# A change to a kernel

A Trainium2 kernel in raw Bass. Each change is traced through the code before it is run; then its result is given, and at the end why.

## The inputs

From the reference program:

~~~python
kernel_name = 'mk_perceiver_d2_seqx_r8_5a59be'
~~~

The reference program's inputs, by name, type and shape:

~~~text
x: float32 [16, 64, 256]
ctx_512: float32 [16, 1601, 64]
L0_xattn_Wq: float32 [2048, 256]
L0_xattn_w_kc_q: float32 [16, 128, 192]
L0_xattn_w_kc_kv: float32 [16, 128, 64]
L0_xattn_W_qr: float32 [16, 192, 64]
L0_xattn_W_kr: float32 [16, 64, 64]
L0_xattn_Wo: float32 [256, 2048]
L0_attn_W_q: float32 [256, 256]
L0_attn_W_k: float32 [256, 256]
L0_attn_W_v: float32 [256, 256]
L0_attn_W_o: float32 [256, 256]
L0_ffn_gate_w: float32 [16, 256]
L0_ffn_w_gate: float32 [16, 256, 176]
L0_ffn_w_up: float32 [16, 256, 176]
L0_ffn_w_down: float32 [16, 176, 256]
L0_ffn_sw_gate: float32 [256, 352]
L0_ffn_sw_up: float32 [256, 352]
L0_ffn_sw_down: float32 [352, 256]
L1_xattn_Wq: float32 [256, 256]
L1_xattn_Wkv_expand: float32 [512, 64]
L1_xattn_Wout: float32 [256, 256]
L1_attn_ln_w: float32 [256]
L1_attn_ln_b: float32 [256]
L1_attn_Wk: float32 [256, 256]
L1_attn_Wv: float32 [256, 256]
L1_attn_Wr: float32 [256, 256]
L1_attn_Wo: float32 [256, 256]
L1_attn_mix_k: float32 [256]
L1_attn_mix_v: float32 [256]
L1_attn_mix_r: float32 [256]
L1_attn_time_decay: float32 [256]
L1_attn_current_token_weight: float32 [256]
L1_ffn_gate_w: float32 [64, 256]
L1_ffn_gu_w: float32 [64, 128, 256]
L1_ffn_dp_w: float32 [64, 256, 64]
L1_ffn_sh_gate_w: float32 [64, 256]
L1_ffn_sh_up_w: float32 [64, 256]
L1_ffn_sh_down_w: float32 [256, 64]
L1_ffn_sh_gate1_w: float32 [1, 256]
~~~

## The kernel

This version passes the check below. Parts that the changes do not touch are left out, as marked.

~~~python
from contextlib import ExitStack
import concourse.bass as bass
from concourse import mybir
F32 = mybir.dt.float32
F32R = mybir.dt.float32r
BF16 = mybir.dt.bfloat16
ALU = mybir.AluOpType
ACT = mybir.ActivationFunctionType
AX = mybir.AxisListType
P = 128
BATCH, SEQ, HID = 16, 64, 256
TOK = BATCH * SEQ
TILES = TOK // P
HC = HID // P
BLK = 512
EPS = 1e-5
NEG = -1.0e30
HEADS = 16
# ... lines 19 to 39 left out
    def link(ins):
        n[0] += 1
        ins.then_inc(sem, 1)
        eng.wait_ge(sem, n[0])
    return link
def layernorm(nc, sems, name, X, ident, outs, affine=None, s_affine=None, twice=False, loads=None, x_load=None):
    with ExitStack() as ctx:
# ... lines 47 to 52 left out
        psT = [ctx.enter_context(nc.psum_tensor(f"{name}_psT{i}", [P, BLK], F32)) for i in range(4)]
        s_dve, s_var, s_sd, s_xn, s_tr, s_hi, s_lo = (
            sem(n) for n in ("dve", "var", "sd", "xn", "tr", "hi", "lo"))
        with nc.Block() as block:
# ... lines 57 to 61 left out
            def _(dve):
                link = chain(dve, s_dve)
                def normalise(n, x, signal):
# ... lines 65 to 72 left out
                    dve.tensor_scalar(var[:, :], mv[:, :, 1], EPS, None, ALU.add).then_inc(s_var, 1)
                    dve.wait_ge(s_sd, n + 1)
                    link(dve.reciprocal(r0[:, :], sd[:, :]))
                    link(dve.tensor_tensor(t0[:, :], r0[:, :], r0[:, :], ALU.mult))
                    link(dve.tensor_tensor(t0[:, :], t0[:, :], var[:, :], ALU.mult))
                    link(dve.tensor_scalar(t0[:, :], t0[:, :], -0.5, 1.5, ALU.mult, ALU.add))
                    link(dve.tensor_tensor(rstd[:, :], r0[:, :], t0[:, :], ALU.mult))
                    for t in range(TILES):
                        last = dve.tensor_scalar(xn[:, t, :], x[:, t, :], mv[:, t, 0:1], rstd[:, t:t + 1],
                                                 ALU.subtract, ALU.mult)
# ... lines 83 to 85 left out
                if twice:
                    link(normalise(0, X, False))
                    link(dve.tensor_tensor(X[:, :, :], X[:, :, :], xn[:, :, :], ALU.add))
                    normalise(1, xn, True)
                else:
                    normalise(0, X, True)
                if affine is not None:
                    dve.wait_ge(s_affine, 16)
                for g in range(4):
                    c, half = g % 2, g // 2
                    cols = slice(half * BLK, half * BLK + BLK)
                    if len(outs) == 2:
                        dve.wait_ge(s_hi, g + 1)
                        dve.tensor_tensor(outs[1][:, c, cols], psT[g][:, :], outs[0][:, c, cols].bitcast(F32),
                                          ALU.subtract).then_inc(s_lo, 1)
                    elif g % 2:
                        dve.wait_ge(s_tr, g + 1)
                        if affine is None:
                            dve.tensor_copy(outs[0][:, c, cols], psT[g][:, :]).then_inc(s_lo, 1)
                        else:
                            w, b = affine
                            dve.tensor_scalar(outs[0][:, c, cols], psT[g][:, :], w[:, c:c + 1], b[:, c:c + 1],
                                              ALU.mult, ALU.add).then_inc(s_lo, 1)
            @block.tensor
            def _(pe):
                for g in range(4):
                    c, half = g % 2, g // 2
                    for j in range(4):
# ... lines 114 to 116 left out
                        last = pe.transpose(psT[g][:, j * P:(j + 1) * P], xn[:, t, c * P:(c + 1) * P], ident[:, :])
                    last.then_inc(s_tr, 1)
            @block.scalar
            def _(act):
# ... lines 121 to 125 left out
                for g in range(4):
                    c, half = g % 2, g // 2
                    cols = slice(half * BLK, half * BLK + BLK)
                    if len(outs) == 2:
                        act.wait_ge(s_tr, g + 1)
                        act.activation(outs[0][:, c, cols], psT[g][:, :], ACT.Copy).then_inc(s_hi, 1)
                    elif g % 2 == 0:
                        act.wait_ge(s_tr, g + 1)
                        if affine is None:
                            act.activation(outs[0][:, c, cols], psT[g][:, :], ACT.Copy).then_inc(s_hi, 1)
                        else:
                            w, b = affine
                            act.activation(outs[0][:, c, cols], psT[g][:, :], ACT.Identity,
# ... lines 139 to 143 left out
def make_rope(nc, sems, ctx, raw, s_raw, cosN, sinN, KV):
# ... lines 145 to 148 left out
    def piece(pool, b, bk, u):
# ... lines 150 to 155 left out
        pool.tensor_tensor(ta, raw[:, k0:k1, :], c, ALU.mult).then_inc(s_prod, 1)
        pool.tensor_tensor(tb[:, :, 0:H], raw[:, k0:k1, H:DC], s[:, :, 0:H], ALU.mult).then_inc(s_prod, 1)
        pool.tensor_tensor(tb[:, :, H:DC], raw[:, k0:k1, 0:H], s[:, :, H:DC], ALU.mult).then_inc(s_prod, 1)
        pool.wait_ge(s_prod, (b * 7 + u) * 3 + 3)
        pool.tensor_tensor(KV[bk % 4][:, k0:k1, :], ta, tb, ALU.add).then_inc(s_rope, 1)
# ... lines 161 to 256 left out
def latent_attention(nc, sems, X, xnT, ident, Md, V, src, raw, s_raw, KV, rope, s_rope):
    with ExitStack() as ctx:
        sb = lambda n, s, d=F32: ctx.enter_context(nc.sbuf_tensor("la_" + n, s, d))
        sem = lambda n: sems("la_" + n)
        ps = lambda n, w: ctx.enter_context(nc.psum_tensor("la_" + n, [P, w], F32))
# ... lines 262 to 274 left out
        psT = [ps(f"psT{i}", BLK) for i in range(3)]
        psV = [ps(f"psV{i}", BLK) for i in range(2)]
        psM = ps("psM", BLK)
        (s_sA, s_sB, s_mxA, s_mxB, s_m, s_mT, s_mrow, s_tp, s_ex, s_add, s_part, s_sum, s_sm,
         s_pv, s_rs, s_ctx, s_msc, s_mhi, s_mlo, s_zero) = (
            sem(n) for n in ("sA", "sB", "mxA", "mxB", "m", "mT", "mrow", "tp", "ex", "add", "part", "sum",
# ... lines 281 to 289 left out
        def place(kt):
            return kt if kt < 4 else 4 if kt == KT - 1 else kt + 2
# ... lines 292 to 300 left out
        def rows(kt):
            return KLAST if kt == KT - 1 else P
        def tiles(g):
            return range(2 * g, min(2 * g + 2, KT))
        def k_round(pe, slot, g):
            for j, kt in enumerate(range(8 * g, min(8 * g + 8, KT), 2)):
                n = rows(kt)
                last = pe.transpose(psM[:, j * P:j * P + n], KV[slot][0:n, kt:kt + 2, :].rearrange("p t d -> p (t d)"),
# ... lines 309 to 352 left out
        def exponents(pe, n, pt, g):
# ... lines 354 to 361 left out
            for j, kt in enumerate(tiles(g)):
                m = rows(kt)
                o = psT[g % 3][0:m, j * QP:(j + 1) * QP]
                pe.matmul(o, KThi[bb][:, kt * P:kt * P + m], queries(pt, 0, 4), start=True, stop=False)
                last = pe.matmul(o, KTlo[bb][:, kt * P:kt * P + m], Qm[pt % 2][:, :], start=False, stop=True)
            last.then_inc(s_tp, 1)
        def values(pe, quad, pt, kslot, kts):
# ... lines 369 to 372 left out
            for kt in kts:
                n = rows(kt)
                for k in range(2):
                    last = pe.matmul(psV[pt // 2 % 2][64 * k:64 * k + 64, 0:QP], KV[kslot][0:n, kt, :],
                                     PT[(pt + k) % 4][0:n, place(kt), :], start=(kt == 0), stop=(kt == KT - 1))
# ... lines 378 to 408 left out
        with nc.Block() as block:
# ... lines 410 to 419 left out
            def _(pool):
                def partial(n, pt):
# ... lines 422 to 425 left out
                    pool.tensor_tensor(part[:, :, :], p[:, 6:10, :], p[:, 10:14, :], ALU.add).then_inc(s_add, 1)
                    pool.wait_ge(s_add, 2 * n + 1)
                    pool.tensor_tensor(part[:, 0:2, :], part[:, 0:2, :], part[:, 2:4, :], ALU.add).then_inc(s_add, 1)
                    pool.wait_ge(s_add, 2 * n + 2)
                    pool.tensor_tensor(p[:, PARTIAL, :], part[:, 0, :], part[:, 1, :], ALU.add).then_inc(s_part, 1)
# ... lines 431 to 444 left out
            def _(pe):
# ... lines 446 to 459 left out
                def step(i, pt, last):
# ... lines 461 to 486 left out
                for pt in range(PB):
                    step(0, pt, False)
                with pe.Fori(1, TURNS - 1) as i:
                    for pt in range(PB):
                        step(i, pt, False)
                for pt in range(PB):
                    step(TURNS - 1, pt, True)
# ... lines 494 to 497 left out
            def _(act):
# ... lines 499 to 522 left out
                def exps(n, pt, quad, g):
# ... lines 524 to 529 left out
                    act.activation(PT[pt % 4][0:m, place(kts[0]):place(kts[0]) + len(kts), :].rearrange("p t q -> p (t q)"),
                                   psT[g % 3][0:m, 0:QP * len(kts)], ACT.Exp).then_inc(s_ex, 1)
# ... lines 532 to 556 left out
            def _(dve):
# ... lines 558 to 593 left out
                def maximum_a(n, k):
                    dve.wait_ge(s_sA, n * 2 + k + 1)
                    dve.tensor_reduce(nm[:, k, 0:1], psS[:, 0:KA], AX.X, ALU.max, negate=True).then_inc(s_mxA, 1)
                def maximum_b(n, k):
                    U = n * 2 + k
                    dve.wait_ge(s_sB, U + 1)
                    dve.tensor_reduce(nm[:, k, 1:2], psS[:, 0:KB], AX.X, ALU.max, negate=True).then_inc(s_mxB, 1)
# ... lines 601 to 604 left out
                def sum_tiles(n, pt, quad):
# ... lines 606 to 609 left out
                    dve.tensor_reduce(sums[pt % 2][:, :], PT[pt % 4][:, 0:6, :].rearrange("p t q -> p q t"),
                                      AX.X, ALU.add).then_inc(s_sum, 1)
                def quotient(quad, b, qq, half):
# ... lines 613 to 618 left out
                    dve.tensor_tensor(ctx_all[:, h:h + 2, bass.ds(b, 1), :].rearrange("p j b s -> p j (b s)"),
                                      psV[qq][:, q].rearrange("p (j s) -> p j s", j=2),
                                      rsum[:, q].rearrange("p (j s) -> p j s", j=2), ALU.mult).then_inc(s_ctx, 1)
# ... lines 622 to 625 left out
                def turn(i, last, steps):
                    for pt in steps:
# ... lines 628 to 649 left out
        s_o, s_x = sem("o"), sem("x")
        psO = [psS, psM]
        with nc.Block() as block:
            @block.tensor
            def _(pe):
                for t in range(TILES):
# ... lines 656 to 661 left out
                    last.then_inc(s_o, 1)
            @block.vector
            def _(dve):
                for t in range(TILES):
                    dve.wait_ge(s_o, t + 1)
                    dve.tensor_tensor(X[:, t, :], X[:, t, :], psO[t % 2][:, 0:HID], ALU.add).then_inc(s_x, 1)
def head_attention(nc, sems, name, X, qin, ident, wq, s_w, mask_value, keys, values, out_w):
    shared = values is None
    with ExitStack() as ctx:
        sb = lambda n, s, d=F32: ctx.enter_context(nc.sbuf_tensor(f"{name}_{n}", s, d))
        sem = lambda n: sems(f"{name}_{n}")
        ps = lambda n: ctx.enter_context(nc.psum_tensor(f"{name}_{n}", [P, BLK], F32))
# ... lines 674 to 685 left out
        E = [sb(f"E{i}", [P, HEADS, SEQ]) for i in range(2)]
        mx, sm, rs = (sb(n, [P, HEADS]) for n in ("mx", "sm", "rs"))
        if shared:
            v = sb("v", [P, TILES, HID])
            pbar = sb("pbar", [P, 2, SEQ])
            pbT = sb("pbT", [P, P])
            blockmask = sb("blockmask", [P, P])
# ... lines 693 to 700 left out
        psT = [ps("psT0"), ps("psT1")]
        s_pool, s_c2, s_z, s_p, s_pe, s_kb, s_kbp, s_s, s_dch, s_D, s_E, s_rs, s_En, s_free = (
            sem(n) for n in ("pool", "c2", "z", "p", "pe", "kb", "kbp", "s", "dch", "D", "E", "rs", "En", "free"))
        s_a, s_ae, s_b, s_be, s_o, s_oe, s_f, s_fe = (sem(n) for n in ("a", "ae", "b", "be", "o", "oe", "f", "fe"))
        s_D2 = sem("D2")
        NV = TILES if shared else BATCH // 2
        def steps(T):
            return [(k, T - k) for k in range(5) if 0 <= T - k < TILES]
        with nc.Block() as block:
            @block.gpsimd
            def _(pool):
# ... lines 712 to 714 left out
                if shared:
                    link(pool.memset(blockmask[:, :], 0.0))
                    for k in range(2):
                        link(pool.memset(blockmask[64 * k:64 * k + 64, 64 * k:64 * k + 64], 1.0))
# ... lines 719 to 729 left out
                for blk in range(2):
                    pool.wait_ge(s_pe, 4 + 2 * (blk + 1))
                    for b in range(8 * blk + 1, 8 * blk + 8, 2):
                        for c in range(HC):
                            last = pool.tensor_tensor(
                                kblk[:, c, b, :, :],
                                kT[:, c, b * SEQ:(b + 1) * SEQ].unsqueeze(1).broadcast_to([P, HPC, SEQ]),
                                headmask[:, :].unsqueeze(2).broadcast_to([P, HPC, SEQ]), ALU.mult)
                        last.then_inc(s_kbp, 1)
                for T in range(TILES):
                    pool.wait_ge(s_rs, T + 1)
                    e = E[T % 2]
                    pool.tensor_tensor(e[:, :, :], e[:, :, :], rs[:, :].unsqueeze(2).broadcast_to([P, HEADS, SEQ]),
                                       ALU.mult).then_inc(s_En, 1)
            @block.tensor
            def _(pe):
# ... lines 746 to 763 left out
                for g in range(NV):
                    o = bank()
                    if shared:
# ... lines 767 to 776 left out
                    n += 1
                pe.wait_ge(s_pe, n)
                pe.wait_ge(s_c2, 1)
                pe.wait_ge(s_z, 1 if shared else 2)
                def tail(k, T):
                    if k == 1 and shared:
                        pe.wait_ge(s_a, T + 1)
                        if T:
                            pe.wait_ge(s_ae, T)
                        pe.transpose(psT[0][:, 0:P], pbar[:, :, :].rearrange("p a k -> p (a k)"),
                                     ident[:, :]).then_inc(s_b, 1)
                    elif k == 1:
                        pe.wait_ge(s_En, T + 1)
                        for g in range(2):
                            if T:
                                pe.wait_ge(s_ae, 2 * T - 1 + g)
                            for j in range(4):
                                last = pe.transpose(psT[g][:, j * P:(j + 1) * P],
                                                    E[T % 2][:, 8 * g + 2 * j:8 * g + 2 * j + 2, :].rearrange(
                                                        "p h k -> p (h k)"), ident[:, :])
                            last.then_inc(s_b, 1)
                    elif k == 2 and shared:
                        pe.wait_ge(s_ae, T + 1)
                        if T:
                            pe.wait_ge(s_oe, T)
                        for c in range(HC):
                            last = pe.matmul(psT[1][:, c * P:(c + 1) * P], v[:, T, c * P:(c + 1) * P], pbT[:, :],
                                             start=True, stop=True)
                        last.then_inc(s_o, 1)
                    elif k == 2:
                        pe.wait_ge(s_ae, 2 * T + 2)
                        if T:
                            pe.wait_ge(s_o, T)
                        if T >= 2:
                            pe.wait_ge(s_fe, T - 1)
                        for p in range(PAIRS):
                            for bb in range(2):
                                last = pe.matmul(psP[0][64 * bb:64 * bb + 64, 32 * p:32 * p + 32],
                                                 AT[:, p, 64 * bb:64 * bb + 64],
                                                 vblk[:, 2 * T + bb, p, :, :].rearrange("p a d -> p (a d)"),
                                                 start=True, stop=True)
                        last.then_inc(s_be, 1)
                    elif k == 3 and not shared:
                        pe.wait_ge(s_o, T + 1)
                        if T:
                            pe.wait_ge(s_oe, T)
                        for c in range(HC):
                            last = pe.transpose(psP[1][:, c * P:(c + 1) * P], Os[:, c * P:(c + 1) * P], ident[:, :])
                        last.then_inc(s_D2, 1)
                        pe.wait_ge(s_oe, T + 1)
                        pe.wait_ge(s_o, min(T + 2, TILES))
                        if T:
                            pe.wait_ge(s_fe, T)
                        for c in range(HC):
                            last = pe.matmul(psP[0][:, HID:2 * HID], oT[:, c, :], out_w[:, c, :],
                                             start=(c == 0), stop=(c == HC - 1))
                        last.then_inc(s_f, 1)
                    elif k == 3:
                        pe.wait_ge(s_oe, T + 1)
                        if T:
                            pe.wait_ge(s_fe, T)
                        for c in range(HC):
                            last = pe.matmul(psP[0][:, 0:HID], oT[:, c, :], out_w[:, c, :],
                                             start=(c == 0), stop=(c == HC - 1))
                        last.then_inc(s_f, 1)
                def scores(T):
                    pe.wait_ge(s_kb, T + 1)
                    pe.wait_ge(s_kbp, T + 1)
                    if T >= 2:
                        pe.wait_ge(s_D, T - 1)
                    for c in range(HC):
                        for bb in range(2):
                            pe.matmul(psS[T % 2][c][64 * bb:64 * bb + 64, :], identb[:, 64 * bb:64 * bb + 64],
                                      causal[:, :, :].rearrange("p h k -> p (h k)"), start=True, stop=False)
                        for bb in range(2):
                            b = 2 * T + bb
                            last = pe.matmul(psS[T % 2][c][64 * bb:64 * bb + 64, :],
                                             qT[:, c, b * SEQ:(b + 1) * SEQ],
                                             kblk[:, c, b, :, :].rearrange("p h k -> p (h k)"),
                                             start=False, stop=True)
# ... lines 857 to 866 stand in the diff
                n = 0
                for dst in (qT, kT):
                    for blk in range(2):
                        for oc in range(HC):
                            act.wait_ge(s_p, n + 1)
                            act.activation(dst[:, oc, blk * BLK:(blk + 1) * BLK], psP[n % 2][:, :],
                                           ACT.Copy).then_inc(s_pe, 1)
                            n += 1
                if not shared:
                    act.wait_ge(s_z, 2)
                for g in range(NV):
                    act.wait_ge(s_p, n + 1)
                    if shared:
                        act.activation(v[:, g, :], psP[n % 2][:, 0:HID], ACT.Copy).then_inc(s_pe, 1)
                    else:
                        for half in range(2):
                            src_ = psP[n % 2][64 * half:64 * half + 64, :].rearrange(
                                "p (b j a d) -> p b j a d", b=2, j=PAIRS, a=2)
                            for bb in range(2):
                                last = act.activation(vblk[64 * half:64 * half + 64, 2 * g + bb, :, half, :],
                                                      src_[:, bb, :, half, :], ACT.Copy)
# ... lines 888 to 894 stand in the diff
                                if shared:
                                    act.wait_ge(s_a, T - 1)
                                else:
                                    act.wait_ge(s_b, 2 * T - 2)
                            act.activation(E[T % 2][:, :, :], D[T % 2][:, :, :], ACT.Exp, scale=scale).then_inc(s_E, 1)
                        elif k == 1 and not shared:
                            if T:
                                act.wait_ge(s_be, T)
                            for g in range(2):
                                act.wait_ge(s_b, 2 * T + g + 1)
                                act.activation(AT[:, 4 * g:4 * g + 4, :].rearrange("p j q -> p (j q)"), psT[g][:, :],
                                               ACT.Copy).then_inc(s_ae, 1)
                        elif k == 2 and shared:
                            act.wait_ge(s_o, T + 1)
                            if T:
                                act.wait_ge(s_f, T)
                            act.activation(oT[:, :, :].rearrange("p c t -> p (c t)"), psT[1][:, 0:HID],
                                           ACT.Copy).then_inc(s_oe, 1)
                        elif k == 2:
                            act.wait_ge(s_be, T + 1)
                            if T:
                                act.wait_ge(s_D2, T)
                            act.activation(Os[:, :], psP[0][:, 0:HID], ACT.Copy).then_inc(s_o, 1)
            @block.vector
            def _(dve):
                link = chain(dve, s_dch)
                dve.tensor_copy(identb[:, :], ident[:, :]).then_inc(s_z, 1)
                dve.wait_ge(s_c2, 1)
                for blk in range(2):
                    dve.wait_ge(s_pe, 4 + 2 * (blk + 1))
                    for b in range(8 * blk, 8 * blk + 8, 2):
                        for c in range(HC):
                            last = dve.tensor_tensor(
                                kblk[:, c, b, :, :],
                                kT[:, c, b * SEQ:(b + 1) * SEQ].unsqueeze(1).broadcast_to([P, HPC, SEQ]),
                                headmask[:, :].unsqueeze(2).broadcast_to([P, HPC, SEQ]), ALU.mult)
                        last.then_inc(s_kb, 1)
                for step in range(TILES + 4):
                    for k, T in steps(step):
                        if k == 0:
                            s3 = [psS[T % 2][c][:, :].rearrange("p (h k) -> p h k", h=HPC) for c in range(HC)]
                            dve.wait_ge(s_s, T + 1)
                            for c in range(HC):
                                last = dve.tensor_reduce(mx[:, c * HPC:(c + 1) * HPC], s3[c], AX.X, ALU.max)
                            link(last)
                            if T >= 2:
                                dve.wait_ge(s_E, T - 1)
                            for c in range(HC):
                                last = dve.tensor_tensor(D[T % 2][:, c * HPC:(c + 1) * HPC, :], s3[c],
# ... lines 944 to 965 stand in the diff
                                if T:
                                    dve.wait_ge(s_f, T)
                                dve.tensor_copy(oT[:, :, :].rearrange("p c t -> p (c t)"),
                                                psP[1][:, 0:HID]).then_inc(s_oe, 1)
# ... lines 970 to 981 stand in the diff
        sem = lambda n: sems(f"{name}_{n}")
        ps = lambda n: ctx.enter_context(nc.psum_tensor(f"{name}_{n}", [P, BLK], F32))
        EW = router.shape[-1]
        SW = 6 * P
        WW = SW + P
        Wraw = [sb(f"Wraw{i}", [P, WW]) for i in range(2)]
        Whi = [sb(f"Whi{i}", [P, WW], F32R) for i in range(2)]
        Wlo = [sb(f"Wlo{i}", [P, SW], F32R) for i in range(2)]
        rw = sb("rw", [P, HC, EW])
        rhi, rlo = sb("rhi", [P, HC, EW], F32R), sb("rlo", [P, HC, EW], F32R)
        L = sb("L", [P, TILES, EW])
        m8 = sb("m8", [P, TILES, 8])
        gt, eq, cum, rst, ex = (sb(n, [P, TILES, E]) for n in ("gt", "eq", "cum", "rst", "ex"))
        need, ssum, rsum, sg = (sb(n, [P, TILES]) for n in ("need", "ssum", "rsum", "sg"))
        cmb = [sb(f"cmb{i}", [P, TILES, P]) for i in range(2 if gated else 1)]
        cT = [sb(f"cT{i}", [P, TOK], F32R) for i in range(2 if gated else 1)]
        a = [sb(f"a{i}", [P, BLK]) for i in range(2)]
        t = sb("t", [P, BLK])
        h = [sb(f"h{i}", [P, BLK]) for i in range(2)]
        hhi = [sb(f"hhi{i}", [P, BLK], F32R) for i in range(2)]
        hlo = [sb(f"hlo{i}", [P, BLK], F32R) for i in range(2)]
        yT = sb("yT", [P, HC, TOK])
        acc = [[ps(f"acc{o}{b}") for b in range(2)] for o in range(HC)]
        psG = [ps("psG0"), ps("psG1")]
        psU, psC = ps("psU"), ps("psC")
        s_wr = [sem(f"wr{i}") for i in range(2)]
        (s_r, s_rs, s_l, s_le, s_dch, s_z, s_e, s_c, s_ct, s_cte, s_whi, s_wlo, s_g, s_u, s_cc, s_a, s_t, s_h, s_hhi,
         s_hlo, s_d, s_y, s_ye, s_yv, s_tr, s_x) = (
            sem(n) for n in ("r", "rs", "l", "le", "dch", "z", "e", "c", "ct", "cte", "whi", "wlo", "g", "u", "cc",
                             "a", "t", "h", "hhi", "hlo", "d", "y", "ye", "yv", "tr", "x"))
        NC = len(cT)
        LAST = NT - 1
        def tiles(eng, body):
            for j in range(3):
                body(j, j % 2)
            with eng.Fori(1, (NT - 3) // 2) as i:
                body(2 * i + 1, 1)
                body(2 * i + 2, 0)
            body(LAST - 1, 1)
            body(LAST, 0)
        with nc.Block() as block:
            @block.sync
            def _(sp):
                sp.dma_start(rw[:], router).then_inc(s_r, 16)
                def load(j, slot):
                    if not isinstance(j, int) or j >= 2:
                        sp.wait_ge(s_wlo, j - 1)
                    sp.dma_start(Wraw[slot][:, :], stream[j]).then_inc(s_wr[slot], 16)
                tiles(sp, load)
                if out is not None:
                    view = out.rearrange("(t p) h -> p t h", p=P)
                    for T in range(TILES):
                        sp.wait_ge(s_x, T + 1)
                        sp.dma_start(view[:, T, :], X[:, T, :]).then_inc(s_out, 16)
                    sp.wait_ge(s_out, 16 * TILES)
            @block.gpsimd
            def _(pool):
                pool.memset(rst[:, :, :], 1.0).then_inc(s_z, 1)
                for c in cmb:
                    pool.memset(c[:, :, :], 0.0).then_inc(s_z, 1)
                pool.wait_ge(s_z, 1 + NC)
                pool.memset(rst[:, :, 0:1], 0.0).then_inc(s_z, 1)
                if not gated:
                    pool.memset(cmb[0][:, :, E:E + 1], 1.0).then_inc(s_z, 1)
                def split_lo(j, slot):
                    pool.wait_ge(s_whi, j + 1)
                    pool.tensor_tensor(Wlo[slot][:, :], Wraw[slot][:, 0:SW], Whi[slot][:, 0:SW].bitcast(F32),
                                       ALU.subtract).then_inc(s_wlo, 1)
                def tile(j, slot):
                    for blk in range(2):
                        r = 2 * j + blk
                        pool.wait_ge(s_hhi, r + 1)
                        pool.tensor_tensor(hlo[blk][:, :], h[blk][:, :], hhi[blk][:, :].bitcast(F32),
                                           ALU.subtract).then_inc(s_hlo, 1)
                        if blk == 0 and not (isinstance(j, int) and j == LAST):
                            split_lo(j + 1, 1 - slot)
                split_lo(0, 0)
                tiles(pool, tile)
            @block.tensor
            def _(pe):
# ... lines 1062 to 1093 left out
                def tile(j, slot):
                    const = isinstance(j, int)
                    for blk in range(2):
# ... lines 1097 to 1100 left out
                        if not (const and r < 2):
                            pe.wait_ge(s_a, r - 1)
# ... lines 1103 to 1131 left out
            def _(act):
# ... lines 1133 to 1138 left out
                if gated:
                    act.activation(sg[:, :], L[:, :, E], ACT.Exp, scale=-1.0).then_inc(s_e, 1)
# ... lines 1141 to 1153 left out
                def tile(j, slot):
                    for blk in range(2):
# ... lines 1156 to 1159 left out
                        act.activation(a[blk][:, :], psG[blk][:, :], ACT.Silu).then_inc(s_a, 1)
# ... lines 1161 to 1172 left out
            def _(dve):
# ... lines 1174 to 1179 left out
                for T in range(TILES):
                    last = dve.max(m8[:, T, :], L[:, T, 0:E])
                link(last)
                wide = lambda col: col.broadcast_to([P, TILES, E])
                logits, kth = L[:, :, 0:E], m8[:, :, K - 1:K]
# ... lines 1185 to 1187 left out
                dve.tensor_reduce(need[:, :], gt[:, :, :], AX.X, ALU.add)
                flat = lambda x: x[:, :, :].rearrange("p t e -> p (t e)")
                link(dve.tensor_tensor_scan(flat(cum), flat(rst), flat(eq), 0.0, ALU.mult, ALU.add))
                link(dve.tensor_scalar(need[:, :], need[:, :], -1.0, float(K), ALU.mult, ALU.add))
                link(dve.tensor_tensor(cum[:, :, :], cum[:, :, :], need[:, :].unsqueeze(2).broadcast_to([P, TILES, E]),
                                       ALU.is_le))
                link(dve.tensor_tensor(eq[:, :, :], eq[:, :, :], cum[:, :, :], ALU.mult))
                link(dve.tensor_tensor(gt[:, :, :], gt[:, :, :], eq[:, :, :], ALU.add))
                dve.wait_ge(s_e, 3 if gated else 2)
                link(dve.tensor_tensor(ex[:, :, :], ex[:, :, :], gt[:, :, :], ALU.mult))
                link(dve.tensor_reduce(ssum[:, :], ex[:, :, :], AX.X, ALU.add))
                link(dve.reciprocal(rsum[:, :], ssum[:, :]))
                link(dve.tensor_tensor(ex[:, :, :], ex[:, :, :], rsum[:, :].unsqueeze(2).broadcast_to([P, TILES, E]),
                                       ALU.mult))
                lo0 = E if gated else E + 1
                link(dve.tensor_copy(cmb[0][:, :, 0:E].bitcast(F32R), ex[:, :, :]))
                last = dve.tensor_tensor(cmb[0][:, :, lo0:lo0 + E], ex[:, :, :], cmb[0][:, :, 0:E], ALU.subtract)
                if gated:
                    link(dve.tensor_scalar(sg[:, :], sg[:, :], 1.0, None, ALU.add))
# ... lines 1207 to 1210 left out
                def tile(j, slot):
                    for blk in range(2):
                        r = 2 * j + blk
                        dve.wait_ge(s_a, r + 1)
                        dve.wait_ge(s_u, r + 1)
                        dve.tensor_tensor(t[:, :], a[blk][:, :], psU[:, :], ALU.mult).then_inc(s_t, 1)
# ... lines 1217 to 1220 left out
                        dve.tensor_tensor(h[blk][:, :], t[:, :], psC[:, :], ALU.mult).then_inc(s_h, 1)
# ... lines 1222 to 1226 left out
                for T in range(TILES):
                    dve.wait_ge(s_tr, T + 1)
                    dve.tensor_tensor(X[:, T, :], X[:, T, :], banks[T % 4][:, 0:HID], ALU.add).then_inc(s_x, 1)
def time_mix(nc, sems, X, xT, w, cols, s_w):
    with ExitStack() as ctx:
# ... lines 1232 to 1245 left out
        s_dch, s_pch, s_mix, s_pr, s_ev, s_dy, s_np, s_arg, s_exp, s_ekv, s_p2, s_rw, s_o, s_x, s_z, s_den = (
# ... lines 1247 to 1250 left out
        before = lambda x, c: x[:, c, :].rearrange("p (b t) -> p b t", t=SEQ)[:, :, 0:SEQ - 1]
        with nc.Block() as block:
            @block.tensor
            def _(pe):
# ... lines 1255 to 1268 left out
                for T in range(TILES):
# ... lines 1270 to 1272 left out
                    last.then_inc(s_o, 1)
# ... lines 1274 to 1286 left out
            def _(pool):
# ... lines 1288 to 1291 left out
                for c in range(HC):
                    pool.wait_ge(s_exp, 4 * c + 2)
                    pool.tensor_tensor(dx[:, c, :], ek[:, c, :], v[:, c, :], ALU.mult).then_inc(s_ekv, 1)
                    pool.wait_ge(s_exp, 4 * c + 4)
                    pool.tensor_tensor(sx[:, c, :], ec[:, c, :], v[:, c, :], ALU.mult).then_inc(s_p2, 1)
                    pool.wait_ge(s_den, c + 1)
                    pool.tensor_tensor(normp[:, c, :], ep[:, c, :], den[:, c, 0:TOK], ALU.mult).then_inc(s_p2, 1)
            @block.vector
            def _(dve):
# ... lines 1301 to 1306 left out
                for m, mix in enumerate(("mix_k", "mix_v", "mix_r")):
                    for c in range(HC):
                        dve.scalar_tensor_tensor(mixed[m][:, c, :], dx[:, c, :], cols[mix][:, c:c + 1], sx[:, c, :],
                                                 ALU.mult, ALU.add).then_inc(s_mix, 1)
                dve.wait_ge(s_dy, 1)
                dve.wait_ge(s_z, 4)
                link(dve.tensor_scalar(decay[:, :], decay[:, :], -1.0, None, ALU.mult))
                for c in range(HC):
                    link(dve.tensor_scalar(dec[:, c, :], xT[:, c, :], 0.0, decay[:, c:c + 1], ALU.mult, ALU.add))
# ... lines 1316 to 1318 left out
                for c in range(HC):
                    link(dve.tensor_tensor_scan(norm[:, c, :], dec[:, c, :], k[:, c, :], NEG, ALU.add, ALU.max))
                    link(dve.tensor_copy(rest(normp, c), before(norm, c)))
                    dve.scalar_tensor_tensor(ed[:, c, :], normp[:, c, :], decay[:, c:c + 1], norm[:, c, :],
                                             ALU.add, ALU.subtract).then_inc(s_arg, 1)
                    dve.tensor_tensor(ek[:, c, :], k[:, c, :], norm[:, c, :], ALU.subtract).then_inc(s_arg, 1)
                    link(dve.scalar_tensor_tensor(cn[:, c, :], k[:, c, :], cw[:, c:c + 1], normp[:, c, :],
                                                  ALU.add, ALU.max))
                    dve.tensor_tensor(ep[:, c, :], normp[:, c, :], cn[:, c, :], ALU.subtract).then_inc(s_arg, 1)
                    dve.scalar_tensor_tensor(ec[:, c, :], k[:, c, :], cw[:, c:c + 1], cn[:, c, :],
                                             ALU.add, ALU.subtract).then_inc(s_arg, 1)
                for c in range(HC):
                    dve.wait_ge(s_exp, 4 * c + 2)
                    dve.tensor_tensor_scan(den[:, c, 1:TOK + 1], ed[:, c, :], ek[:, c, :], 0.0,
                                           ALU.mult, ALU.add).then_inc(s_den, 1)
                    dve.wait_ge(s_ekv, c + 1)
                    link(dve.tensor_tensor_scan(num[:, c, 1:TOK + 1], ed[:, c, :], dx[:, c, :], 0.0,
                                                ALU.mult, ALU.add))
                    dve.wait_ge(s_exp, 4 * c + 4)
                    link(dve.tensor_tensor(cn[:, c, :], ep[:, c, :], num[:, c, 0:TOK], ALU.mult))
                    dve.wait_ge(s_p2, 2 * c + 1)
                    link(dve.tensor_tensor(cn[:, c, :], cn[:, c, :], sx[:, c, :], ALU.add))
                    dve.wait_ge(s_p2, 2 * c + 2)
                    link(dve.tensor_tensor(dec[:, c, :], normp[:, c, :], ec[:, c, :], ALU.add))
                    link(dve.reciprocal(dec[:, c, :], dec[:, c, :]))
                    link(dve.tensor_tensor(cn[:, c, :], cn[:, c, :], dec[:, c, :], ALU.mult))
                    dve.wait_ge(s_ev, 12)
                    dve.tensor_tensor(rwkv[:, c, :], cn[:, c, :], r[:, c, :], ALU.mult).then_inc(s_rw, 1)
                for T in range(TILES):
                    dve.wait_ge(s_o, T + 1)
                    dve.tensor_tensor(X[:, T, :], X[:, T, :], bank[T][:, 0:HID], ALU.add).then_inc(s_x, 1)
def perceiver(nc, src, out, upto=99, start=0):
    with ExitStack() as top:
        sb = lambda n, s, d=F32: top.enter_context(nc.sbuf_tensor(n, s, d))
        sem = lambda n: nc.alloc_semaphore(n)
        sems = Semaphores(nc)
        X = sb("X", [P, TILES, HID])
# ... lines 1356 to 1359 left out
        if start:
            with nc.Block() as block:
# ... lines 1362 to 1368 left out
                def _(sp):
                    for k in range(2):
                        sp.dma_start(X[:, 4 * k:4 * k + 4, :], x_view[:, 4 * k:4 * k + 4, :]).then_inc(s_x[k], 16)
                    sp.wait_ge(s_x[0], 16)
                    sp.wait_ge(s_x[1], 16)
        if start == 0:
          with ExitStack() as ctx:
# ... lines 1376 to 1385 left out
            with ExitStack() as wctx:
                w = latent_weight_buffers(nc, wctx)
                s_w = {n: sems("w_" + n) for n in w}
                with nc.Block() as block:
# ... lines 1390 to 1399 left out
                    def _(sp):
                        for k in range(2):
                            sp.dma_start(X[:, 4 * k:4 * k + 4, :], x_view[:, 4 * k:4 * k + 4, :]).then_inc(s_x[k], 16)
# ... lines 1403 to 1411 left out
                layernorm(nc, sems, "ln0", X, ident, (xnT,), loads=loads, x_load=s_x)
                latent_weights(nc, sems, Md, V, w, s_w, src, raw, s_raw, rope, s_rope)
            latent_attention(nc, sems, X, xnT, ident, Md, V, src, raw, s_raw, KV, rope, s_rope)
            sems.recycle()
        if start <= 1 < upto:
          with ExitStack() as ctx:
# ... lines 1418 to 1424 left out
            layernorm(nc, sems, "ln1", X, ident, (xnT,), loads=loads)
            head_attention(nc, sems, "a0", X, xnT, ident, w["a0_wq"], list(s_w.values()), -1.0e9,
                           (w["a0_wk"], xnT, w["a0_wv"]), None, w["a0_wo"])
        if start <= 2 < upto:
          with ExitStack() as ctx:
            s3 = lambda n, s, d=F32: ctx.enter_context(nc.sbuf_tensor(n, s, d))
            xhi, xlo = s3("f0_xhi", [P, HC, TOK], F32R), s3("f0_xlo", [P, HC, TOK], F32R)
            layernorm(nc, sems, "ln2", X, ident, (xhi, xlo))
            experts(nc, sems, "f0", X, xhi, xlo, ident, src["f0_stream"], src["f0_router"], 16, 4, 25, False)
            sems.recycle()
        if start <= 3 < upto:
          with ExitStack() as ctx:
# ... lines 1437 to 1445 left out
            layernorm(nc, sems, "ln3", X, ident, (xnT,), loads=loads)
            head_attention(nc, sems, "x1", X, xnT, ident, w["x1_wq"], list(s_w.values()), NEG,
                           (w["x1_wk"], w["x1_lat"], w["x1_wv"]), "latent", w["x1_wo"])
        if start <= 4 < upto:
          with ExitStack() as ctx:
# ... lines 1451 to 1463 left out
            layernorm(nc, sems, "ln4", X, ident, (xT,), affine=(col["ln_w"], col["ln_b"]), s_affine=s_cols, twice=True,
                      loads=loads)
            time_mix(nc, sems, X, xT, w, col, s_w)
        if start <= 5 < upto:
          with ExitStack() as ctx:
            s6 = lambda n, s, d=F32: ctx.enter_context(nc.sbuf_tensor(n, s, d))
            xhi, xlo = s6("f1_xhi", [P, HC, TOK], F32R), s6("f1_xlo", [P, HC, TOK], F32R)
            layernorm(nc, sems, "ln5", X, ident, (xhi, xlo))
            experts(nc, sems, "f1", X, xhi, xlo, ident, src["f1_stream"], src["f1_router"], 64, 8, 33, True, out, s_out)
        else:
            with nc.Block() as block:
                @block.sync
                def _(sp):
                    sp.dma_start(out.rearrange("(t p) h -> p t h", p=P), X[:]).then_inc(s_out, 16)
# ... lines 1478 to 1506 left out
def layouts(a):
# ... lines 1508 to 1537 left out
    E, I, NT = 16, 176, 25
    flat = lambda w: w.transpose(1, 0, 2).reshape(HID, -1)
    owner = np.minimum(np.arange(NT * P) // I, E)
    sel = np.zeros((P, NT * P), np.float32)
    for half in range(2):
        sel[owner + (E + 1) * half, np.arange(NT * P)] = 1.0
    d["f0_stream"] = stream(np.concatenate([flat(a["L0_ffn_w_gate"]), a["L0_ffn_sw_gate"]], 1),
                            np.concatenate([flat(a["L0_ffn_w_up"]), a["L0_ffn_sw_up"]], 1),
                            np.concatenate([a["L0_ffn_w_down"].reshape(E * I, HID), a["L0_ffn_sw_down"]], 0), sel, NT)
    d["f0_router"] = by_chunk(a["L0_ffn_gate_w"].T)
    E, I, NT = 64, 64, 33
    sel = np.zeros((P, NT * P), np.float32)
    n = np.arange(E * I)
    for half in range(2):
        sel[n // I + E * half, n] = 1.0
        sel[half, E * I:E * I + I] = 1.0
    gu = a["L1_ffn_gu_w"]
    to_cols = lambda w: w.transpose(2, 0, 1).reshape(HID, -1)
    d["f1_stream"] = stream(np.concatenate([to_cols(gu[:, :I]), a["L1_ffn_sh_gate_w"].T], 1),
                            np.concatenate([to_cols(gu[:, I:]), a["L1_ffn_sh_up_w"].T], 1),
                            np.concatenate([a["L1_ffn_dp_w"].transpose(0, 2, 1).reshape(E * I, HID),
# ... lines 1559 to 1562 left out
~~~

## The check

Each version is built for the chip and then run in the instruction-level simulator with its race detector on. The run must end, and the outputs must be finite and agree with the reference within bounds. A version can fail by a data race, a semaphore race, a deadlock, NaN or inf, wrong values, a read of memory that it has not written, or a refusal by the build. The simulator fills memory that was never written with NaN and refuses most reads of bytes that still belong to an earlier tile. The race detector takes semaphore waits and drains, with what follows from them, as order. Queue order serves between TensorE's matmuls and transposes, except in the row-tile case below; on another engine it does not order a compute instruction's write after an earlier compute instruction's read, whatever the distance. It also counts as data races, when nothing orders them, two engines on one PSUM bank and 32-partition quadrant, reads included; two matmuls from different row tiles of one tiling mode into one bank and quadrant; and two Pool instructions in which different Q7 cores both read or both write the same 16 partitions, the cores being counted from each operand's start partition. A wait on an engine's compute instruction covers its earlier compute instructions. Most reads of SBUF or PSUM bytes last written under another tensor's name are refused, padding included.

## Change 1, to the kernel above

~~~diff
--- before.py
+++ after.py
@@ -857,10 +857,13 @@
                     last.then_inc(s_s, 1)
                 scores(0)
                 for step in range(TILES + 4):
+                    for k, T in steps(step):
+                        if k >= 2:
+                            tail(k, T)
                     if step + 1 < TILES:
                         scores(step + 1)
                     for k, T in steps(step):
-                        if k > 0:
+                        if k == 1:
                             tail(k, T)
             @block.scalar
             def _(act):
@@ -888,7 +891,7 @@
                         last.then_inc(s_pe, 1)
                     n += 1
                 for step in range(TILES + 4):
-                    for k, T in steps(step):
+                    for k, T in sorted(steps(step), key=lambda kt: (2, 0, 1).index(kt[0]) if kt[0] < 3 else 3):
                         if k == 0:
                             act.wait_ge(s_D, T + 1)
                             if T >= 2:
@@ -944,22 +947,6 @@
                                                          mx[:, c * HPC:(c + 1) * HPC].unsqueeze(2).broadcast_to(
                                                              [P, HPC, SEQ]), ALU.subtract)
                             last.then_inc(s_D, 1)
-                        if k == 1:
-                            if shared:
-                                dve.wait_ge(s_En, T + 1)
-                                if T:
-                                    dve.wait_ge(s_b, T)
-                                for a in range(2):
-                                    last = dve.tensor_reduce(pbar[:, a, :], E[T % 2][:, :, :].rearrange("p h k -> p k h"),
-                                                             AX.X, ALU.add) if a == 0 else \
-                                        dve.tensor_copy(pbar[:, 1, :], pbar[:, 0, :])
-                                    if a == 0:
-                                        link(last)
-                                last.then_inc(s_a, 1)
-                                dve.wait_ge(s_b, T + 1)
-                                if T:
-                                    dve.wait_ge(s_o, T)
-                                dve.tensor_tensor(pbT[:, :], psT[0][:, 0:P], blockmask[:, :], ALU.mult).then_inc(s_ae, 1)
                         if k == 3:
                             if not shared:
                                 dve.wait_ge(s_D2, T + 1)
@@ -970,12 +957,31 @@
                             dve.wait_ge(s_f, T + 1)
                             o = psP[0][:, 0:HID] if shared else psP[0][:, HID:2 * HID]
                             dve.tensor_tensor(X[:, T, :], X[:, T, :], o, ALU.add).then_inc(s_fe, 1)
+                    for k, T in steps(step):
+                        if k == 1 and shared:
+                            dve.wait_ge(s_En, T + 1)
+                            if T:
+                                dve.wait_ge(s_b, T)
+                            for a in range(2):
+                                last = dve.tensor_reduce(pbar[:, a, :], E[T % 2][:, :, :].rearrange("p h k -> p k h"),
+                                                         AX.X, ALU.add) if a == 0 else \
+                                    dve.tensor_copy(pbar[:, 1, :], pbar[:, 0, :])
+                                if a == 0:
+                                    link(last)
+                            last.then_inc(s_a, 1)
+                    for k, T in steps(step):
                         if k == 0:
                             dve.wait_ge(s_E, T + 1)
                             link(dve.tensor_reduce(sm[:, :], E[T % 2][:, :, :], AX.X, ALU.add))
                             if T:
                                 dve.wait_ge(s_En, T)
                             dve.reciprocal(rs[:, :], sm[:, :]).then_inc(s_rs, 1)
+                    for k, T in steps(step):
+                        if k == 1 and shared:
+                            dve.wait_ge(s_b, T + 1)
+                            if T:
+                                dve.wait_ge(s_o, T)
+                            dve.tensor_tensor(pbT[:, :], psT[0][:, 0:P], blockmask[:, :], ALU.mult).then_inc(s_ae, 1)
 def experts(nc, sems, name, X, xhi, xlo, ident, stream, router, E, K, NT, gated, out=None, s_out=None):
     with ExitStack() as ctx:
         sb = lambda n, s, d=F32: ctx.enter_context(nc.sbuf_tensor(f"{name}_{n}", s, d))
~~~

### Trace

1. Hunks in order.
 - PE loop: per step it now issues `tail(k, T)` for `k >= 2`, then `scores(step + 1)`, then `tail(1, step - 1)`. It touches psT, psP, psS, AT, pbT, oT.
 - ACT loop: the pairs are sorted to k = 2, 0, 1, then the rest. It touches oT or Os, E, AT.
 - DVE removal: the k == 1 block (pbar, pbT) leaves the first loop.
 - DVE addition: the order becomes k=0 maxima and D, k=3, pbar, k=0 sm and rs, pbT. Semaphores s_a, s_ae, s_E, s_En, s_b, s_o. No allocation, shape or operand changes.

2. Python first. `steps(s)` gives (k, s-k) with 0 <= s-k < 8. The sort key indexes `(2, 0, 1)` only for k < 3, so `.index` never raises. `tail(4, T)` matches no branch, as before. For each k, T still rises 0..7 on every engine. Each semaphore here has one incrementing engine within a mode: s_o is PE in shared mode and ACT otherwise, chosen at build. Every `wait_ge` therefore keeps its meaning as a count. `link` counts in emission order, and so stays consistent after the move.

3. Shared mode (a0, `values is None`), first trips.
 - Step 0: PE has scores(0), then scores(1), which has no s_D wait. DVE waits s_s>=1, writes D[0], s_D=1, then waits s_E>=1. ACT needs s_D>=1 and gives it. DVE sums, s_rs=1; Pool gives s_En=1.
 - Step 1: PE scores(2) waits s_D>=1, met. Then tail(1,0) waits s_a>=1. DVE waits s_s>=2, D[1], s_D=2; pbar(0) waits s_En>=1 and has no s_b wait; s_a=1. PE transposes, s_b=1. DVE waits s_E>=2 (ACT needs s_D>=2), then s_En>=1 before rs, then s_b>=1, and pbT gives s_ae=1.
 - Step 2: PE tail(2,0) needs s_ae>=1, gives s_o=1. ACT k=2 needs s_o>=1, gives s_oe=1, then exp(2) needs s_D>=3 and s_a>=1. Both come.

4. Shared mode, middle step s=5. Can the earlier tails block?
 - PE tail(2,3) waits s_ae>=4, pbT(3) from DVE step 4, and s_oe>=3, ACT step 4. tail(3,2) waits s_oe>=3 and s_fe>=2, DVE step 4. scores(6) waits s_D>=5, DVE step 4. tail(1,4) waits s_a>=5 and s_ae>=4.
 - s_a=5 comes from DVE step 5: before it stand s_s>=6 (scores(5), PE step 4), s_E>=4, s_f>=3 (tail(3,2), already issued), s_En>=5 (Pool after s_rs=5, DVE step 4) and s_b>=4 (tail(1,3), PE step 4).
 - ACT step 5: s_o>=4 from tail(2,3), s_f>=3 from tail(3,2), s_D>=6 from DVE's first loop, s_a>=4 from the previous step.
 - DVE then waits s_E>=6, s_En>=5, s_b>=5, s_o>=4. All sources stand ahead of any wait on DVE's later work, so there is no cycle.

5. Shared tail end. Step 8 has no k=0: tail(2,6), tail(3,5), tail(1,7); DVE k=3 wants s_f>=6, which tail(3,5) gives; s_a=8, s_b=8, s_ae=8. Step 9 has tail(2,7) and ACT k=2 T=7 with s_f>=7 from tail(3,6). Step 10: tail(3,7) waits s_oe>=8, s_fe>=7. Everything drains.

6. Is shared memory still protected?
 - E[T%2]: exp(T) waits s_a>=T-1, which covers pbar(T-2), the later DVE read; pbar itself waited s_En, covering Pool's pass.
 - pbar(T) waits s_b>=T, so the transpose of T-1 has read it. That transpose followed s_a, so DVE's own copy from `pbar[:, 0, :]` is also ordered.
 - pbT(T) waits s_o>=T, matmul T-1 complete. psT[0] is rewritten only after s_ae>=T; psT[1] only after s_oe>=T; psP[0] only after s_fe>=T. oT: ACT waits s_f>=T.

7. DVE's own write-after-read pairs, since its queue does not order them here. Does moving pbar leave sm, mx or rs bare? sm(T) is rewritten after reciprocal(T-1). Between them stands `link(last)` on the maxima of step T, and a wait on that instruction covers the earlier reciprocal. mx is read by the D subtraction and rewritten next step; `link(dve.tensor_reduce(sm...` stands between. rs waits s_En>=T, so Pool has read it. sm to reciprocal is linked. psS banks: scores(T) waits s_D>=T-1, which covers both maxima and subtractions of T-2.

8. Non-shared mode (x1), the tighter case: psP[0] holds the k=2 output in columns 0:256 and the k=3 output in 256:512, one bank. Step s=5:
 - tail(2,3) waits s_ae>=8 (ACT step 4, k=1 T=3), s_o>=3 (ACT step 4), s_fe>=2 (DVE step 4).
 - ACT k=2 T=3 waits s_be>=4, just issued, and s_D2>=3, the transposes of tail(3,2).
 - tail(3,2) waits s_o>=3 and s_oe>=2, transposes into psP[1], s_D2=3; then s_oe>=3, s_o>=4, s_fe>=2.
 
 Could s_o>=4 be stuck behind ACT's exp? It is not: k=2 is now ACT's first item of the step, and ACT step 4 needs only s_D>=5, s_b>=6 (exp T=4) and s_b>=8 (AT T=3), from DVE step 4 and PE steps 3 and 4. DVE's s_oe=3 needs s_s>=6 from scores(5), PE step 4, and s_E>=4; its pending step-4 wait s_E>=5 is served by ACT step 4.

9. Bank conflicts there. PE's tail(3,2) product is behind s_o>=4, so ACT's Os(3) read has ended. DVE reads columns 256:512 after s_f>=3; the next PE write to the bank is tail(2,4), which waits s_fe>=3. For T=1, tail(2,1) at step 3 precedes tail(3,0), so no DVE read is open. At T=7, `min(T + 2, TILES)` keeps the wait at 8.

10. The remaining non-shared buffers. tail(1,4) waits s_En>=5 and s_ae>=7+g, so AT(3)'s reads of psT[g] are complete. ACT AT(4) waits s_be>=4, issued earlier in the same PE step. exp(5) waits s_b>=8, the transposes of T=3 from E[1]. Os: ACT waits s_D2>=T. oT: DVE waits s_f>=T. At step 8, ACT AT(7) waits s_be>=7 from tail(2,6), and s_b>=16 from tail(1,7), both in PE step 8.

11. Values: the instructions are unchanged; pbar still reads E after Pool's scaling (`s_En, T + 1`), and sm still reads unscaled E, since Pool waits s_rs>=T+1. The PE matmul groups in each bank start and stop without interleaving: a tail is issued whole before scores begins. The projection lines and psS declaration are left out, but the reorder does not reach them.

12. Weighing: no cycle, no unprotected buffer and no changed count was found. The riskiest spot is non-shared tail(3,T) waiting `s_o, min(T + 2, TILES)` in the same step; `tail(2)` issued just before it and ACT's k=2-first order close it. The forecast is a pass.

Verdict before the run: it passes the check (chance of passing: 93 in 100).

### Result

The version passed the check.

## Why change 1 passed

A near version deadlocked:

~~~text
DeadlockException: Deadlock detected!
simulate(): machine quiescent with 22 timeline(s) still parked — deadlock:
  core 0 I-10732: parked on SemWait { wait: SyncWait { sync_type: semaphore, id: 127, ant_name: Some("x1_rs"), wait_mode: sem_ge_imm, wait_value: Some(4), wait_reg: None }, receive_overhead_ns: 35 }
  core 0 I-10911: parked on SemWait { wait: SyncWait { sync_type: semaphore, id: 134, ant_name: Some("x1_o"), wait_mode: sem_ge_imm, wait_value: Some(2), wait_reg: None }, receive_overhead_ns: 29 }
[cut]
~~~

From that version to this one:

~~~diff
--- before.py
+++ after.py
@@ -892,5 +892,5 @@
                     n += 1
                 for step in range(TILES + 4):
-                    for k, T in steps(step):
+                    for k, T in sorted(steps(step), key=lambda kt: (2, 0, 1).index(kt[0]) if kt[0] < 3 else 3):
                         if k == 0:
                             act.wait_ge(s_D, T + 1)
~~~

The riskiest place is the non-shared `tail(3, T)`, which waits `pe.wait_ge(s_o, min(T + 2, TILES))` and which this change puts before `tail(1, ...)` in each PE step. At step 3, `tail(3, 0)` needs `s_o` 2, which ACT's k=2, T=1 copy into `Os` gives in that same step. The `sorted` line makes this copy ACT's first item. It needs only `s_be` 2 from `tail(2, 1)`, already issued, and `s_D2` 1 from the transposes inside `tail(3, 0)`.

In the near version ACT kept 0, 1, 2. Its k=1, T=2 copies wait `s_b` 5 and 6 from `tail(1, 2)`, which PE issues only after `tail(3, 0)`. PE waits for ACT's k=2 and ACT for PE's k=1: a cycle.

The message shows `x1_o` parked at 2, which is that PE wait. `x1_rs` parked at 4 is likely Pool at T=3: DVE is held at `s_f` 1, so its fourth reciprocal never comes. The shared case has no ACT k=1 item.

The rule comes from the code: each queue issues in order, so a wait must not need an item placed behind one that the waiter feeds only later. In the original kernel PE issued `tail(1)` before `tail(3)`, which fed ACT's old order.

The trace in hindsight. The forecast was right. Step 8 decided it: it met the `s_o` wait and closed it with ACT's k=2-first order. It tested the exp as the possible blocker; the near run's blocker is the k=1 copy waiting on `s_b`.

Two claims are false. Step 8 says "ACT step 4 needs only s_D>=5, s_b>=6 (exp T=4) and s_b>=8 (AT T=3)". That step also waits `s_be` 3, for both k=2, T=2 and k=1, T=3, and `s_D2` 2. PE supplies these in step 4, so the conclusion stands. Step 11 says that "The PE matmul groups in each bank start and stop without interleaving". In `scores` the groups of both `bb` halves are started in one `psS` bank before either is stopped. They lie in different 32-partition quadrants and the change does not touch them, so no value changes.

Step 11 set aside left-out projection lines. The pass settles the doubts on cycles and reused buffers for the simulator; a chip was not run.

To carry over. When a software-pipelined loop's stages are reordered on one engine, take each same-step wait between two engines and check that the producer's queue has nothing ahead of it that the waiting engine supplies only later. Do this for each mode of a shared function.
